# A change to a kernel

A Trainium2 kernel in Tile for eight cores. Each change is traced through the code before it is run; then its result is given, and at the end why.

## The inputs

From the reference program:

~~~python
kernel_name = 'mk_flamingo_gated_d2_seqx_r4_5016f5'
~~~

The reference program's inputs, by name, type and shape, before any split over the cores:

~~~text
x: bfloat16 [8, 256, 512]
ctx_2048: bfloat16 [8, 256, 512]
g_xattn: bfloat16 [2]
g_ffn: bfloat16 [2]
L0_xattn_Wh: bfloat16 [4, 128, 128]
L0_xattn_wg_w: bfloat16 [512, 512]
L0_xattn_wo_w: bfloat16 [512, 512]
L0_xattn_gn_gamma: bfloat16 [512]
L0_xattn_gn_beta: bfloat16 [512]
L0_ffn_W_up: bfloat16 [512, 512]
L0_ffn_W_down: bfloat16 [512, 512]
L0_ffn_W_gate: bfloat16 [8, 512]
L0_ffn_W_expert: bfloat16 [512, 512]
L1_ffn_w_gate: bfloat16 [512, 64]
L1_ffn_w_shared_up: bfloat16 [512, 256]
L1_ffn_w_shared_down: bfloat16 [128, 512]
L1_ffn_w_up: bfloat16 [64, 512, 128]
L1_ffn_w_down: bfloat16 [64, 64, 512]
~~~

## The kernel

This version passes the check below.

~~~python
from contextlib import ExitStack
import ml_dtypes
import numpy as np
import concourse.bass as bass
from concourse import mybir
BF = mybir.dt.bfloat16
HF = mybir.dt.float16
F32 = mybir.dt.float32
ALU = mybir.AluOpType
ACT = mybir.ActivationFunctionType
AX = mybir.AxisListType
NC8 = [list(range(8))]
D = 512
NE = 64
NPAIR = 33
GUARD_ENGINES = (mybir.EngineType.PE, mybir.EngineType.Activation, mybir.EngineType.DVE)
SC = float(1.0 / np.sqrt(32.0))
def input_shard_spec():
    return {"x": (None, ("core_a", "core_b", "hbm"), None)}
def _tables():
    S, H = 256, 4
    gam = 1.0 - 2.0 ** (-5.0 - np.arange(H, dtype=np.float64))
    idx = np.arange(S, dtype=np.float64)
    expo = idx[None, :] - idx[:, None]
    Dm = np.where(expo[None] <= 0, gam[:, None, None] ** expo[None], 0.0)
    Dn = Dm / np.sqrt(Dm.sum(-1))[:, None, :]
    Dn = Dn / np.sqrt(128.0)
    dn = np.zeros((8, 128, 256), np.float32)
    for c in range(8):
        dn[c] = Dn[:, 32 * c : 32 * c + 32, :].reshape(128, 256)
    pre = np.zeros((8, 4, 2, 8, 256), np.float32)
    b = np.arange(8)
    for c in range(8):
        for half in range(2):
            bp = 4 * half + np.arange(4)
            for R in range(8):
                m = (bp[:, None] < b[None, :]) | ((bp[:, None] == b[None, :]) & (R < c))
                pre[c, :, half, R, :] = np.repeat(m.astype(np.float32), 32, axis=1)
    p = np.arange(128)
    tri = ((p[:, None] < p[None, :]) & (p[:, None] // 32 == p[None, :] // 32)).astype(np.float32)
    bind = (p[:, None] // 32 == np.arange(4)[None, :]).astype(np.float32)
    return dn, pre, tri, bind
def kernel(tc, ins, outs):
    nc = tc.nc
    V, S, G, PE, SY = nc.vector, nc.scalar, nc.gpsimd, nc.tensor, nc.sync
    dn, pre, tri, bind = _tables()
    bf = ml_dtypes.bfloat16
    dn_d = nc.inline_tensor(dn, name="dn_tab")
    pre_d = nc.inline_tensor(pre.astype(bf), name="pre_tab")
    cst_d = nc.inline_tensor(np.concatenate([np.eye(128, dtype=np.float32), tri, bind], axis=1).astype(bf), name="cst_tab")
    idh_d = nc.inline_tensor(np.eye(128, dtype=np.float16), name="idh_tab")
    pid = nc.sync.partition_id()
    S.preload_act_table_set("exp_and_others")
    with ExitStack() as st:
        pool = st.enter_context(tc.sbuf_pool(name="sb", bufs=1))
        work = st.enter_context(tc.sbuf_pool(name="wk", bufs=2))
        ps = st.enter_context(tc.psum_pool(name="ps", bufs=2))
        psu = st.enter_context(tc.psum_pool(name="psu", bufs=4))
        acc = st.enter_context(tc.psum_pool(name="acc", bufs=1))
        dram = st.enter_context(tc.tile_pool(name="dr", bufs=1, space=bass.MemoryType.DRAM))
        stA = st.enter_context(ExitStack())
        pa_ = stA.enter_context(tc.sbuf_pool(name="sba", bufs=1))
        nbank = [0]
        def bank(dt=F32, n=512, name="bk"):
            nbank[0] += 1
            if nbank[0] % 3 == 0:
                return ps.tile([128, n], dt, name=name, tag="bk")
            return psu.tile([128, n], dt, name=name, tag="up")
        def small_bank(dt=F32, n=512, name="bk"):
            return ps.tile([128, n], dt, name=name, tag="bk")
        def big_bank(name):
            return psu.tile([128, 512], F32, name=name, tag="up")
        def evac2(out, in_, n):
            V.tensor_copy(out[:, 0 : n // 2], in_[:, 0 : n // 2])
            S.copy(out[:, n // 2 : n], in_[:, n // 2 : n])
        warm = pa_.tile([128, D], BF, name="warm")
        V.memset(warm[:], 0.0)
        def warm_up(n, src=None, out=None):
            lhsT = warm[:, 0:128] if src is None else ident
            src = warm[:] if src is None else src
            out = acc.tile([128, D], F32, name="pwarm", tag="y1")[:] if out is None else out
            for _ in range(n):
                PE.matmul(out=out, lhsT=lhsT, rhs=src, start=True, stop=True)
        cst = pool.tile([128, 260], BF, name="cst")
        idh = pool.tile([128, 128], HF, name="idh")
        xb = pa_.tile([128, 2, D], BF, name="xb")
        ctx = pa_.tile([128, 16, D], BF, name="ctx")
        wh = pa_.tile([128, 4, 128], BF, name="wh")
        wg = pa_.tile([128, 4, D], BF, name="wg")
        wo = pa_.tile([128, 4, D], BF, name="wo")
        wup = pa_.tile([128, 4, D], BF, name="wup")
        wdn = pa_.tile([128, 4, D], BF, name="wdn")
        wex = pa_.tile([128, 4, D], BF, name="wex")
        wgt = pa_.tile([8, D], BF, name="wgt")
        kz = pool.tile([128, 2, 4, D], BF, name="kz")
        cown = pool.tile([128, 2, D], BF, name="cown")
        dnm = pa_.tile([128, 256], F32, name="dnm")
        prem = pool.tile([4, 2, 8, 256], BF, name="prem")
        gam = pa_.tile([128, D], BF, name="gam")
        bet = pa_.tile([128, D], BF, name="bet")
        gates = pool.tile([128, 4], BF, name="gates")
        wgate1 = pool.tile([128, 4, NE], BF, name="wgate1")
        wsu = pool.tile([128, 4, 256], BF, name="wsu")
        wup1 = pool.tile([128, NE, 4, 128], BF, name="wup1")
        def ktile(w):
            return w[:, :].rearrange("(k p) d -> p k d", p=128)
        def bcast(v, n):
            return v[:].rearrange("(o n) -> o n", o=1).to_broadcast([128, n])
        SY.dma_start(out=xb[:], in_=ins["x"][:, :, :].rearrange("b j d -> (b j) d").rearrange("(t p) d -> p t d", p=128))
        SY.dma_start(out=idh[:], in_=idh_d[:, :])
        SY.dma_start(out=gates[:, 0:2], in_=bcast(ins["g_xattn"], 2))
        SY.dma_start(out=gates[:, 2:4], in_=bcast(ins["g_ffn"], 2))
        SY.dma_start(out=cst[:], in_=cst_d[:, :])
        SY.dma_start(out=wh[:], in_=ins["L0_xattn_Wh"][:, :, :].rearrange("h d e -> d h e"))
        cf = ins["ctx_2048"][:, :, :].rearrange("b s d -> (b s) d").rearrange("(q p) d -> p q d", p=128)
        for i in range(4):
            SY.dma_start(out=ctx[:, 4 * i : 4 * i + 4, :], in_=cf[:, 4 * i : 4 * i + 4, :])
        for T in range(2):
            SY.dma_start(out=cown[:, T, :], in_=ins["ctx_2048"][4 * T : 4 * T + 4, bass.ds(pid * 32, 32), :])
        SY.dma_start(out=dnm[:], in_=dn_d[bass.ds(pid, 1), :, :].rearrange("o p t -> (o p) t"))
        SY.dma_start(out=wg[:], in_=ktile(ins["L0_xattn_wg_w"]))
        SY.dma_start(out=gam[:], in_=bcast(ins["L0_xattn_gn_gamma"], D))
        SY.dma_start(out=bet[:], in_=bcast(ins["L0_xattn_gn_beta"], D))
        SY.dma_start(out=wo[:], in_=ktile(ins["L0_xattn_wo_w"]))
        SY.dma_start(out=wup[:], in_=ktile(ins["L0_ffn_W_up"]))
        SY.dma_start(out=wdn[:], in_=ktile(ins["L0_ffn_W_down"]))
        SY.dma_start(out=wex[:], in_=ktile(ins["L0_ffn_W_expert"]))
        SY.dma_start(out=wgt[:], in_=ins["L0_ffn_W_gate"][:, :])
        SY.dma_start(out=wgate1[:], in_=ins["L1_ffn_w_gate"][:, :].rearrange("(p k) e -> p k e", k=4))
        SY.dma_start(out=prem[:], in_=pre_d[bass.ds(pid, 1), :, :, :, :].rearrange("o b h r t -> (o b) h r t"))
        SY.dma_start(out=wsu[:], in_=ins["L1_ffn_w_shared_up"][:, :].rearrange("(p k) e -> p k e", k=4))
        upv = ins["L1_ffn_w_up"][:, :, :].rearrange("e (p k) h -> p e k h", k=4)
        for i in range(8):
            SY.dma_start(out=wup1[:, 8 * i : 8 * i + 8, :, :], in_=upv[:, 8 * i : 8 * i + 8, :, :])
        ident = cst[:, 0:128]
        trim = cst[:, 128:256]
        bindm = cst[:, 256:260]
        order = st.enter_context(ExitStack())
        order.enter_context(tc.manual_schedule(engines={mybir.EngineType.PE, mybir.EngineType.Activation, mybir.EngineType.DVE, mybir.EngineType.Pool}))
        nhalf = pool.tile([128, 2], F32, name="nhalf")
        G.memset(nhalf[:], -0.5)
        one4 = pool.tile([4, 1], BF, name="one4")
        G.memset(one4[:], 1.0)
        v1 = pool.tile([128, 4, 8, 33], BF, name="v1")
        G.memset(v1[:, :, :, 32:33], 1.0)
        warm_up(9)
        class Norm:
            def __init__(self, src, eps, name):
                self.src, self.eps = src, eps
                self.st6 = work.tile([128, 6], F32, name=name + "s")
                self.mv = work.tile([128, 2], F32, name=name + "m")
                self.rs = work.tile([128, 1], F32, name=name + "r")
            def stats(self):
                V.bn_stats(out=self.st6[:], in_=self.src)
            def rstd(self):
                V.bn_aggr(out=self.mv[:], in_=self.st6[:])
                V.tensor_scalar(out=self.rs[:], in0=self.mv[:, 1:2], scalar1=self.eps, scalar2=None, op0=ALU.add)
                G.tensor_tensor(out=self.rs[:], in0=self.rs[:], in1=nhalf[:, 0:1], op=ALU.pow)
            def apply(self, out):
                V.tensor_scalar(out=out, in0=self.src, scalar1=self.mv[:, 0:1], scalar2=self.rs[:], op0=ALU.subtract, op1=ALU.mult)
        def flip(src, bk, strided=False, name="ptt"):
            pt = bk(HF, 1024, name)
            for k in range(4):
                a = src[:, k::4] if strided else src[:, k * 128 : (k + 1) * 128]
                PE.transpose(out=pt[:, k * 128 : k * 128 + 128], in_=a, identity=idh[:])
            return pt
        def flat(t):
            return t.rearrange("p a b -> p (a b)")
        T2 = range(2)
        xT1 = pa_.tile([128, 2, 4, 128], HF, name="xT1")
        n1 = [Norm(xb[:, T, :], 1e-5, "l1") for T in T2]
        xn1 = [work.tile([128, D], HF, name="xn") for T in T2]
        for T in T2:
            n1[T].stats()
        for T in T2:
            n1[T].rstd()
        pw = bank(BF, 1024, "pw")
        whT = pa_.tile([128, 4, 128], BF, name="whT")
        for h in range(4):
            PE.transpose(out=pw[:, h * 128 : h * 128 + 128], in_=wh[:, h, :], identity=ident)
        S.copy(flat(whT[:]), pw[:, 0:512])
        for T in T2:
            n1[T].apply(xn1[T][:])
        pt = [flip(xn1[T], bank) for T in T2]
        pm = bank()
        mh = pa_.tile([128, 4, 128], BF, name="mh")
        for h in range(4):
            PE.matmul(out=pm[:, h * 128 : h * 128 + 128], lhsT=whT[:, h, :], rhs=whT[:, h, :], start=True, stop=True)
        evac2(flat(xT1[:, 0]), pt[0], 512)
        evac2(flat(mh[:]), pm, 512)
        evac2(flat(xT1[:, 1]), pt[1], 512)
        for T in T2:
            G.memset(kz[:, T], 0.0)
        for T in T2:
            for g4 in range(4):
                sl = slice(32 * g4, 32 * g4 + 32)
                G.tensor_copy(kz[sl, T, g4, :], cown[sl, T, :])
        ksq = [work.tile([128, D], BF, name="sq") for T in T2]
        for T in T2:
            G.tensor_tensor(out=ksq[T][:], in0=cown[:, T, :], in1=cown[:, T, :], op=ALU.mult)
        warm_up(4, flat(whT[:]))
        qT = pa_.tile([128, 4, 256], BF, name="qT")
        for T in T2:
            pq = bank()
            for h in range(4):
                PE.matmul(out=pq[:, h * 128 : h * 128 + 128], lhsT=mh[:, h, :], rhs=xT1[:, T, h, :], start=True, stop=True)
            V.tensor_copy(qT[:, 0:2, T * 128 : T * 128 + 128], pq[:, 0:256].rearrange("p (h t) -> p h t", h=2))
            S.copy(qT[:, 2:4, T * 128 : T * 128 + 128], pq[:, 256:512].rearrange("p (h t) -> p h t", h=2))
        ctxT = pa_.tile([128, 4, 8, 256], BF, name="ctxT")
        psc = acc.tile([128, 256], F32, name="psc", tag="y0")
        def scores(b):
            for h in range(4):
                PE.matmul(
                    out=psc[32 * h : 32 * h + 32, :], lhsT=qT[:, h, b * 32 : b * 32 + 32], rhs=ctxT[:, h, b, :],
                    start=b == 0, stop=b == 7, tile_position=(0, 32 * h),
                )
        for b in range(8):
            pt = bank(BF, 1024, "ptc")
            for h in range(4):
                for th in range(2):
                    PE.transpose(
                        out=pt[:, h * 256 + th * 128 : h * 256 + th * 128 + 128],
                        in_=ctx[:, 2 * b + th, h * 128 : h * 128 + 128], identity=ident,
                    )
            V.tensor_copy(ctxT[:, 0:2, b, :], pt[:, 0:512].rearrange("p (h t) -> p h t", h=2))
            S.copy(ctxT[:, 2:4, b, :], pt[:, 512:1024].rearrange("p (h t) -> p h t", h=2))
            if b < 3:
                warm_up(1, flat(xT1[:, 1]))
            if b > 1:
                scores(b - 2)
        scores(6)
        scores(7)
        am = pa_.tile([128, 256], F32, name="am")
        am1 = pa_.tile([128, 256], F32, name="am1")
        ab = pa_.tile([128, 256], BF, name="ab")
        V.tensor_tensor(out=am[:], in0=psc[:], in1=dnm[:], op=ALU.mult)
        V.tensor_scalar(out=am1[:], in0=am[:], scalar1=1.0, scalar2=None, op0=ALU.max)
        V.scalar_tensor_tensor(out=ab[:], in0=am[:], scalar=-1.0, in1=am1[:], op0=ALU.mult, op1=ALU.max)
        tg = pool.tile([128, 4], F32, name="tg")
        V.tensor_scalar(out=tg[:], in0=gates[:], scalar1=2.0, scalar2=80.0, op0=ALU.mult, op1=ALU.min)
        S.activation(out=tg[:], in_=tg[:], func=ACT.Exp)
        Wg_ = pa_.tile([128, 2, D], HF, name="Wg_")
        Wb_ = pa_.tile([128, 2, D], HF, name="Wb_")
        wr = [work.tile([128, D], HF, name="wr") for T in T2]
        for T in T2:
            pg = bank()
            for k in range(4):
                PE.matmul(out=pg[:], lhsT=xT1[:, T, k, :], rhs=wg[:, k, :], start=k == 0, stop=k == 3)
            S.activation(out=wr[T][:], in_=pg[:], func=ACT.Relu)
        pa = bank(BF, 1024, "pa")
        for th in range(2):
            PE.transpose(out=pa[:, th * 128 : th * 128 + 128], in_=ab[:, th * 128 : th * 128 + 128], identity=ident)
        aT = pa_.tile([128, 2, 128], BF, name="aT")
        V.tensor_copy(flat(aT[:]), pa[:, 0:256])
        V.tensor_scalar(out=tg[:], in0=tg[:], scalar1=1.0, scalar2=None, op0=ALU.add)
        V.reciprocal(out=tg[:], in_=tg[:])
        V.tensor_scalar(out=tg[:], in0=tg[:], scalar1=-2.0, scalar2=1.0, op0=ALU.mult, op1=ALU.add)
        V.tensor_tensor(out=Wg_[:, 0, :], in0=wr[0][:], in1=gam[:], op=ALU.mult)
        V.tensor_tensor(out=Wb_[:, 0, :], in0=wr[0][:], in1=bet[:], op=ALU.mult)
        oT = pa_.tile([128, 2, 4, 128], BF, name="oT")
        for T in T2:
            po = bank()
            for h in range(4):
                for b in range(4):
                    for th in range(2):
                        PE.matmul(
                            out=po[:, h * 128 + b * 32 : h * 128 + b * 32 + 32],
                            lhsT=ctx[:, 2 * (4 * T + b) + th, h * 128 : h * 128 + 128], rhs=aT[:, th, h * 32 : h * 32 + 32],
                            start=th == 0, stop=th == 1,
                        )
            evac2(oT[:, T].rearrange("p h t -> p (h t)"), po, 512)
        pOs = []
        for T in T2:
            pO = bank()
            pOs.append(pO)
            for h in range(4):
                PE.matmul(out=pO[:, h * 128 : h * 128 + 128], lhsT=oT[:, T, h, :], rhs=wh[:, h, :], start=True, stop=True)
        no = [Norm(pOs[T][:], 1e-3, "lo") for T in T2]
        for T in T2:
            no[T].stats()
            no[T].rstd()
        V.tensor_tensor(out=Wg_[:, 1, :], in0=wr[1][:], in1=gam[:], op=ALU.mult)
        V.tensor_tensor(out=Wb_[:, 1, :], in0=wr[1][:], in1=bet[:], op=ALU.mult)
        wupT = pa_.tile([128, 4, D], BF, name="wupT")
        wdnT = pa_.tile([128, 4, D], BF, name="wdnT")
        def flip_weight(src, dst, kk, eng):
            pt = bank(BF, 1024, "ptw")
            for k2 in range(2):
                for o in range(4):
                    PE.transpose(
                        out=pt[:, k2 * 512 + o * 128 : k2 * 512 + o * 128 + 128],
                        in_=src[:, o, (2 * kk + k2) * 128 : (2 * kk + k2) * 128 + 128], identity=ident,
                    )
            for k2 in range(2):
                (V.tensor_copy if eng[k2] == "V" else S.copy)(dst[:, 2 * kk + k2, :], pt[:, k2 * 512 : k2 * 512 + 512])
        flip_weight(wup, wupT, 0, "SS")
        flip_weight(wup, wupT, 1, "SS")
        zs, wys = [], []
        for T in T2:
            nmr = work.tile([128, 1], F32, name="nmr")
            V.scalar_tensor_tensor(out=nmr[:], in0=no[T].mv[:, 0:1], scalar=-1.0, in1=no[T].rs[:], op0=ALU.mult, op1=ALU.mult)
            z = work.tile([128, D], HF, name="z")
            S.activation(out=z[:], in_=pOs[T][:], func=ACT.Identity, scale=no[T].rs[:], bias=nmr[:])
            zs.append(z)
        for T in T2:
            wy = work.tile([128, D], HF, name="xn")
            V.tensor_tensor(out=zs[T][:], in0=zs[T][:], in1=Wg_[:, T, :], op=ALU.mult)
            V.tensor_tensor(out=wy[:], in0=zs[T][:], in1=Wb_[:, T, :], op=ALU.add)
            wys.append(wy)
        kmax = pool.tile([4, 2], F32, name="kmax")
        pns = []
        for T in T2:
            pns.append(bank())
            PE.matmul(out=pns[T][0:4, :], lhsT=bindm, rhs=ksq[T][:], start=True, stop=True)
            V.reduce_max(out=kmax[:, T : T + 1], in_=pns[T][0:4, :], axis=AX.X)
        flip_weight(wdn, wdnT, 0, "SS")
        warm_up(3, oT[:, 1].rearrange("p h t -> p (h t)"))
        wyT = pa_.tile([128, 2, 4, 128], HF, name="wyT")
        x1 = pa_.tile([128, 2, D], F32, name="x1")
        pt = [flip(wys[T], bank) for T in T2]
        for T in T2:
            evac2(wyT[:, T].rearrange("p k t -> p (k t)"), pt[T], 512)
        n2 = []
        for T in T2:
            p_ = bank()
            for k in range(4):
                PE.matmul(out=p_[:], lhsT=wyT[:, T, k, :], rhs=wo[:, k, :], start=k == 0, stop=k == 3)
            V.scalar_tensor_tensor(out=x1[:, T, :], in0=p_[:], scalar=tg[:, 0:1], in1=xb[:, T, :], op0=ALU.mult, op1=ALU.add)
            n2.append(Norm(x1[:, T, :], 1e-5, "l2"))
            n2[T].stats()
            n2[T].rstd()
        flip_weight(wdn, wdnT, 1, "SS")
        wgtT = pa_.tile([128, 4, 8], BF, name="wgtT")
        ptg = bank(BF, 1024, "ptg")
        for k in range(4):
            PE.transpose(out=ptg[:, k * 8 : k * 8 + 8], in_=wgt[:, k * 128 : k * 128 + 128], identity=ident[0:8, 0:8])
        S.copy(flat(wgtT[:]), ptg[:, 0:32])
        warm_up(4, wyT[:, 1].rearrange("p k t -> p (k t)"))
        xT2 = pa_.tile([128, 2, 4, 128], HF, name="xT2")
        uT = pa_.tile([128, 2, 4, 128], HF, name="uT")
        x2 = pool.tile([128, 2, D], F32, name="x2")
        qb = pool.tile([128, 2, D], HF, name="qb")
        xn2 = [work.tile([128, D], HF, name="xn") for T in T2]
        for T in T2:
            n2[T].apply(xn2[T][:])
        pt = [flip(xn2[0], bank)]
        warm_up(2, xn2[0][:])
        pt.append(flip(xn2[1], bank))
        for T in T2:
            evac2(xT2[:, T].rearrange("p k t -> p (k t)"), pt[T], 512)
        class Ffn:
            def __init__(self, T):
                self.T = T
            def logits(self):
                self.pl = bank()
                for k in range(4):
                    PE.matmul(out=self.pl[:, 0:8], lhsT=xT2[:, self.T, k, :], rhs=wgtT[:, k, :], start=k == 0, stop=k == 3)
            def top2(self):
                t8 = work.tile([128, 8], F32, name="t8")
                V.max(out=t8[:], in_=self.pl[:, 0:8])
                self.e2 = work.tile([128, 1], F32, name="e2")
                V.tensor_tensor(out=self.e2[:], in0=t8[:, 1:2], in1=t8[:, 0:1], op=ALU.subtract)
                S.activation(out=self.e2[:], in_=self.e2[:], func=ACT.Exp)
            def top2_sum(self):
                r1 = work.tile([128, 1], F32, name="r1")
                V.tensor_scalar(out=r1[:], in0=self.e2[:], scalar1=1.0, scalar2=None, op0=ALU.add)
                V.reciprocal(out=r1[:], in_=r1[:])
                self.rw = work.tile([128, 1], F32, name="rw")
                V.scalar_tensor_tensor(out=self.rw[:], in0=self.e2[:], scalar=r1[:], in1=r1[:], op0=ALU.mult, op1=ALU.add)
                V.tensor_tensor(out=self.rw[:], in0=self.rw[:], in1=tg[:, 2:3], op=ALU.mult)
            def up(self):
                self.pu = bank()
                for o in range(4):
                    for k in range(4):
                        PE.matmul(out=self.pu[:, o * 128 : o * 128 + 128], lhsT=wupT[:, k, o * 128 : o * 128 + 128], rhs=xT2[:, self.T, k, :], start=k == 0, stop=k == 3)
            def relu(self):
                ud = uT[:, self.T].rearrange("p k t -> p (k t)")
                V.tensor_scalar(out=ud[:, 0:256], in0=self.pu[:, 0:256], scalar1=0.0, scalar2=None, op0=ALU.max)
                S.activation(out=ud[:, 256:512], in_=self.pu[:, 256:512], func=ACT.Relu)
            def expert(self):
                self.pe = bank()
                for k in range(4):
                    PE.matmul(out=self.pe[:], lhsT=xT2[:, self.T, k, :], rhs=wex[:, k, :], start=k == 0, stop=k == 3)
            def add_expert(self):
                xs = x1[:, self.T, :]
                V.scalar_tensor_tensor(out=xs, in0=self.pe[:], scalar=self.rw[:], in1=xs, op0=ALU.mult, op1=ALU.add)
            def down(self):
                self.pd = bank()
                for k in range(4):
                    PE.matmul(out=self.pd[:], lhsT=uT[:, self.T, k, :], rhs=wdnT[:, k, :], start=k == 0, stop=k == 3)
            def add_down(self):
                V.scalar_tensor_tensor(out=x2[:, self.T, :], in0=self.pd[:], scalar=tg[:, 2:3], in1=x1[:, self.T, :], op0=ALU.mult, op1=ALU.add)
                self.n3 = Norm(x2[:, self.T, :], 1e-5, "l3")
                self.n3.stats()
                self.n3.rstd()
        f0, f1 = Ffn(0), Ffn(1)
        flags = pool.tile([1, 1], mybir.dt.int32, name="flags")
        class Bound:
            def __init__(self, T):
                self.T = T
            def square(self):
                self.sq = work.tile([128, D], BF, name="sq")
                V.tensor_tensor(out=self.sq[:], in0=qb[:, self.T, :], in1=qb[:, self.T, :], op=ALU.mult)
            def norms(self):
                self.pn = small_bank()
                PE.matmul(out=self.pn[0:4, :], lhsT=bindm, rhs=self.sq[:], start=True, stop=True)
            def product(self):
                qm = work.tile([4, 1], F32, name="qm")
                V.reduce_max(out=qm[:], in_=self.pn[0:4, :], axis=AX.X)
                self.pr = work.tile([4, 1], BF, name="prd")
                V.tensor_tensor(out=self.pr[:], in0=qm[:], in1=kmax[:, self.T : self.T + 1], op=ALU.mult)
        def flag(bounds):
            pf = small_bank()
            for n_, b in enumerate(bounds):
                PE.matmul(out=pf[0:1, 0:1], lhsT=b.pr[:], rhs=one4[:], start=n_ == 0, stop=n_ == len(bounds) - 1)
            V.tensor_scalar(out=flags[:], in0=pf[0:1, 0:1], scalar1=4900.0 * 32.0, scalar2=None, op0=ALU.is_gt)
        b0, b1 = Bound(0), Bound(1)
        f0.logits()
        f0.up()
        f0.top2()
        f0.expert()
        f0.relu()
        f0.down()
        f0.top2_sum()
        f0.add_expert()
        f1.logits()
        f1.up()
        f0.add_down()
        f1.top2()
        f1.relu()
        f1.expert()
        f1.down()
        f0.n3.apply(qb[:, 0, :])
        f1.top2_sum()
        f1.add_expert()
        f1.add_down()
        b0.square()
        stA.close()
        pb_ = st.enter_context(tc.sbuf_pool(name="sbb", bufs=1, reuse_waits="tile"))
        pTs = [pb_.tile([128, 4, D], BF, name="pT%d" % i) for i in T2]
        rT = pb_.tile([128, 2, 2, 4, 128], HF, name="rT")
        x3 = x2
        xT4 = pb_.tile([128, 2, 4, 128], HF, name="xT4")
        every = [pb_.tile([4, 8, NE], BF, name="every%d" % T) for T in T2]
        wdn1 = pb_.tile([128, NPAIR, D], BF, name="wdn1")
        gt = [pb_.tile([128, 32, 128], BF, name="gt%d" % T) for T in T2]
        hT = [pb_.tile([128, NPAIR, 128], BF, name="hT%d" % T) for T in T2]
        SY.dma_start(out=wdn1[:, 32, :], in_=ins["L1_ffn_w_shared_down"][:, :])
        dnv = ins["L1_ffn_w_down"][:, :, :].rearrange("(j e2) h d -> (e2 h) j d", e2=2)
        for i in range(4):
            SY.dma_start(out=wdn1[:, 8 * i : 8 * i + 8, :], in_=dnv[:, 8 * i : 8 * i + 8, :])
        ptv = small_bank(BF, 1024, "ptv")
        for k in range(4):
            for T in T2:
                PE.transpose(out=ptv[:, k * 256 + T * 128 : k * 256 + T * 128 + 128], in_=cown[:, T, k * 128 : k * 128 + 128], identity=ident)
        for k in range(4):
            V.tensor_copy(v1[:, k, :, 0:32], ptv[:, k * 256 : k * 256 + 256].rearrange("p (g c) -> p g c", g=8))
        def normalise(T, pr):
            for i in range(2):
                prv = pr[i][:, 0:264].rearrange("p (m c) -> p m c", c=33)
                rc = work.tile([128, 8], F32, name="rc")
                V.reciprocal(out=rc[:], in_=prv[:, :, 32])
                V.tensor_tensor(
                    out=rT[:, 0, T, 2 * i : 2 * i + 2, :].rearrange("p m (g c) -> p (m g) c", c=32), in0=prv[:, :, 0:32],
                    in1=rc[:].rearrange("p (m o) -> p m o", o=1).to_broadcast([128, 8, 32]), op=ALU.mult,
                )
        def pr_banks():
            return [acc.tile([128, 512], F32, name="pr%d" % i, tag="y%d" % i) for i in T2]
        def weighted(T, g4, pT, pr):
            for mt in range(4):
                o = (mt % 2) * 132 + g4 * 33
                for nt in range(4):
                    PE.matmul(out=pr[mt // 2][:, o : o + 33], lhsT=pT[:, nt, mt * 128 : mt * 128 + 128], rhs=v1[:, nt, 4 * T + g4, :], start=nt == 0, stop=nt == 3)
        def attend_true_max(q):
            T, g4 = q // 4, q % 4
            pq, pr = small_bank(), small_bank()
            pT, nmb = hT[0][:, 0:16, :].rearrange("p (n a) b -> p n (a b)", n=4), gt[1]
            kzq = kz[:].rearrange("p t g n -> p (t g) n")
            v1q = v1[:]
            mx = work.tile([128, 1], F32, name="mx", bufs=1)
            rc = work.tile([128, 4], F32, name="rcs", bufs=1)
            qs = qb[:, bass.ds(T, 1), :].rearrange("p o m -> p (o m)")
            ks = kzq[:, bass.ds(q, 1), :].rearrange("p o n -> p (o n)")
            for mt in range(4):
                PE.matmul(out=pq[:], lhsT=qb[:, bass.ds(T, 1), mt * 128 : mt * 128 + 128].rearrange("p o m -> p (o m)"), rhs=ks, start=True, stop=True)
                V.reduce_max(out=mx[:], in_=pq[:], axis=AX.X)
                V.tensor_scalar(out=mx[:], in0=mx[:], scalar1=-1.0, scalar2=None, op0=ALU.mult)
                V.tensor_copy(nmb[:, mt, :], mx[:].to_broadcast([128, 128]))
            for nt in range(4):
                PE.matmul(out=pq[:], lhsT=kzq[:, bass.ds(q, 1), nt * 128 : nt * 128 + 128].rearrange("p o n -> p (o n)"), rhs=qs, start=True, stop=False)
                for mt in range(4):
                    PE.matmul(out=pq[:, mt * 128 : mt * 128 + 128], lhsT=nmb[:, mt, :], rhs=ident, start=False, stop=mt == 3)
                S.activation(out=pT[:, nt, :], in_=pq[:], func=ACT.Exp, scale=SC)
            for mt in range(4):
                for nt in range(4):
                    PE.matmul(out=pr[:, mt * 33 : mt * 33 + 33], lhsT=pT[:, nt, mt * 128 : mt * 128 + 128], rhs=v1q[:, nt, bass.ds(q, 1), :].rearrange("p o c -> p (o c)"), start=nt == 0, stop=nt == 3)
            prv = pr[:, 0:132].rearrange("p (m c) -> p m c", c=33)
            V.reciprocal(out=rc[:], in_=prv[:, :, 32])
            V.tensor_tensor(
                out=rT[:, 1, bass.ds(T, 1), :, bass.ds(g4 * 32, 32)].rearrange("p o m c -> p (o m) c"), in0=prv[:, :, 0:32],
                in1=rc[:].rearrange("p (m o) -> p m o", o=1).to_broadcast([128, 4, 32]), op=ALU.mult,
            )
        def guard():
            rv = nc.values_load(flags[0:1, 0:1], engines=mybir.ALL_ENGINES, min_val=0, max_val=1)
            with tc.If(rv > 0):
                with tc.For_i(0, 8) as q:
                    attend_true_max(q)
            return rv
        pks, prs = {}, {}
        def qk(i):
            T, g4, nt = i // 16, i // 4 % 4, i % 4
            pks[i] = big_bank("pk")
            PE.matmul(out=pks[i][:], lhsT=kz[:, T, g4, nt * 128 : nt * 128 + 128], rhs=qb[:, T, :], start=True, stop=True)
        def exp(i):
            S.activation(out=pTs[i // 4 % 2][:, i % 4, :], in_=pks.pop(i)[:], func=ACT.Exp, scale=SC)
        def pv(q):
            T, g4 = q // 4, q % 4
            if g4 == 0:
                prs[T] = pr_banks()
            weighted(T, g4, pTs[q % 2], prs[T])
        class Tail:
            def __init__(self, T):
                self.T = T
            def residual(self):
                T = self.T
                pt = small_bank(HF, 1024, "ptr")
                for mt in range(4):
                    PE.transpose(out=pt[:, mt * 128 : mt * 128 + 128], in_=rT[:, bass.ds(self.slot, 1), T, mt, :].rearrange("p o m -> p (o m)"), identity=idh[:])
                V.scalar_tensor_tensor(out=x3[:, T, :], in0=pt[:, 0:512], scalar=tg[:, 1:2], in1=x2[:, T, :], op0=ALU.mult, op1=ALU.add)
                n4 = Norm(x3[:, T, :], 1e-5, "l4")
                n4.stats()
                n4.rstd()
                self.xn4 = work.tile([128, D], HF, name="xn")
                n4.apply(self.xn4[:])
            def flip(self):
                pt = flip(self.xn4, small_bank, strided=True)
                evac2(xT4[:, self.T].rearrange("p k t -> p (k t)"), pt, 512)
        class Routing:
            def __init__(self, T):
                self.T = T
            def select(self):
                pl = small_bank()
                for k in range(4):
                    PE.matmul(out=pl[:, 0:NE], lhsT=xT4[:, self.T, k, :], rhs=wgate1[:, k, :], start=k == 0, stop=k == 3)
                self.lgt = work.tile([128, NE], F32, name="lgt")
                V.tensor_copy(self.lgt[:], pl[:, 0:NE])
                m8 = work.tile([128, 8], F32, name="m8")
                self.sel = work.tile([128, NE], BF, name="sel")
                V.max(out=m8[:], in_=self.lgt[:])
                V.tensor_scalar(out=self.sel[:], in0=self.lgt[:], scalar1=m8[:, 5:6], scalar2=None, op0=ALU.is_ge)
            def counts(self):
                T = self.T
                pc = small_bank()
                PE.matmul(out=pc[0:4, 0:NE], lhsT=bindm, rhs=self.sel[:], start=True, stop=True)
                cnt = work.tile([4, NE], BF, name="cnt")
                V.tensor_copy(cnt[:], pc[0:4, 0:NE])
                with tc.collective(replica_groups=NC8, shared_outs=[every[T][:]], sems=1) as cc:
                    (recv,) = cc.sems
                    cc.remote_dma_broadcast_einops(every[T][:], cnt[:], remote_sem=recv, repeat="R p f -> S p R f")
                    cc.wait_inc(recv, 16, acquire=[every[T][:]])
            def weights(self, tanh_):
                self.sg = sg = work.tile([128, NE], F32, name="sg")
                if tanh_:
                    S.activation(out=sg[:], in_=self.lgt[:], func=ACT.Tanh, scale=0.5)
                    V.scalar_tensor_tensor(out=sg[:], in0=sg[:], scalar=1.0, in1=self.sel[:], op0=ALU.add, op1=ALU.mult)
                else:
                    S.activation(out=sg[:], in_=self.lgt[:], func=ACT.Exp, scale=-1.0)
                    V.tensor_scalar(out=sg[:], in0=sg[:], scalar1=1.0, scalar2=None, op0=ALU.add)
                    V.reciprocal(out=sg[:], in_=sg[:])
                    V.tensor_tensor(out=sg[:], in0=sg[:], in1=self.sel[:], op=ALU.mult)
                sw = work.tile([128, 1], F32, name="sw")
                V.reduce_sum(out=sw[:], in_=sg[:], axis=AX.X)
                V.reciprocal(out=sw[:], in_=sw[:])
                V.tensor_scalar(out=sg[:], in0=sg[:], scalar1=sw[:], scalar2=None, op0=ALU.mult)
            def places(self):
                T = self.T
                pp = small_bank()
                PE.matmul(out=pp[:, 0:NE], lhsT=trim, rhs=self.sel[:], start=True, stop=False)
                for half in range(T + 1):
                    for R in range(8):
                        PE.matmul(
                            out=pp[:, 0:NE], lhsT=prem[:, half, R, T * 128 : T * 128 + 128], rhs=every[half][:, R, :],
                            start=False, stop=half == T and R == 7,
                        )
                self.wt = work.tile([128, NE], BF, name="wt")
                V.scalar_tensor_tensor(out=self.wt[:], in0=pp[:, 0:NE], scalar=256.0, in1=self.sg[:], op0=ALU.is_lt, op1=ALU.mult)
            def spread(self):
                T = self.T
                pt = small_bank(BF, 1024, "ptw2")
                PE.transpose(out=pt[0:NE, 0:128], in_=self.wt[:], identity=ident)
                wT = work.tile([NE, 128], BF, name="wT")
                V.tensor_copy(wT[:], pt[0:NE, 0:128])
                wTd = dram.tile([NE, 128], BF, name="wTd%d" % T)
                SY.dma_start(out=wTd[:], in_=wT[:])
                wTv = wTd[:].rearrange("(j e2) t -> e2 j t", e2=2)
                for q in range(2):
                    for e2_ in range(2):
                        SY.dma_start(
                            out=gt[T][64 * e2_ : 64 * e2_ + 64, 16 * q : 16 * q + 16, :],
                            in_=wTv[e2_ : e2_ + 1, 16 * q : 16 * q + 16, :].to_broadcast([64, 16, 128]),
                        )
        pend = []
        def flush(n):
            while len(pend) > n:
                hs, g_, v_, lo, w_ = pend.pop(0)
                sgt = work.tile([128, 512], BF, name="sgt")
                S.activation(out=sgt[lo, 0:w_], in_=g_, func=ACT.Silu)
                V.tensor_tensor(out=hs, in0=sgt[lo, 0:w_], in1=v_, op=ALU.mult)
        def up_shared(T):
            pu = big_bank("pu")
            for half in range(2):
                for k in range(4):
                    PE.matmul(out=pu[:, half * 128 : half * 128 + 128], lhsT=wsu[:, k, 128 * half : 128 * half + 128], rhs=xT4[:, T, k, :], start=k == 0, stop=k == 3)
            pend.append((hT[T][:, 32, :], pu[:, 128:256], pu[:, 0:128], slice(0, 128), 128))
        def up_half(T, jj, par):
            lo = slice(64 * par, 64 * par + 64)
            pu = big_bank("pu")
            for a in range(4):
                e = 2 * (4 * jj + a) + par
                for k in range(4):
                    PE.matmul(out=pu[:, a * 128 : a * 128 + 128], lhsT=wup1[:, e, k, :], rhs=xT4[:, T, k, :], start=k == 0, stop=k == 3)
            pend.append((flat(hT[T][lo, 4 * jj : 4 * jj + 4, :]), pu[0:64, :], pu[64:128, :], lo, 512))
        def up_block(T, jj):
            for par in range(2):
                up_half(T, jj, par)
                flush(0)
        def gate_block(T, jj):
            hs = flat(hT[T][:, 4 * jj : 4 * jj + 4, :])
            G.tensor_tensor(out=hs, in0=hs, in1=flat(gt[T][:, 4 * jj : 4 * jj + 4, :]), op=ALU.mult)
        ov = outs[0][:, :, :].rearrange("(t b) (r j) d -> t b j r d", t=2, r=8)
        def moe_down(T, cuts):
            py = acc.tile([128, D], F32, name="py", tag="y%d" % T)
            for c0, c1 in cuts:
                for n_, j in enumerate([32] + list(range(32))):
                    PE.matmul(out=py[:, c0:c1], lhsT=hT[T][:, j, :], rhs=wdn1[:, j, c0:c1], start=n_ == 0, stop=n_ == 32)
                w_ = c1 - c0
                yo = pb_.tile([128, w_], BF, name="yo%d_%d" % (T, c0))
                fin = pb_.tile([128, 8, w_], BF, name="fin%d_%d" % (T, c0))
                V.scalar_tensor_tensor(out=yo[:], in0=py[:, c0:c1], scalar=tg[:, 3:4], in1=x3[:, T, c0:c1], op0=ALU.mult, op1=ALU.add)
                with tc.collective(replica_groups=NC8, shared_outs=[fin[:]], sems=1) as cc:
                    (recv,) = cc.sems
                    cc.remote_dma_broadcast_einops(fin[:], yo[:], remote_sem=recv, repeat="R p f -> S p R f")
                    cc.wait_inc(recv, 16, acquire=[fin[:]])
                for b in range(4):
                    (S if T and b % 2 else SY).dma_start(out=ov[T, b, :, :, c0:c1], in_=fin[32 * b : 32 * b + 32, :, :])
        t0, t1, r0, r1 = Tail(0), Tail(1), Routing(0), Routing(1)
        for i in range(4):
            qk(i)
        def step(i):
            exp(i)
            if i + 4 < 32:
                qk(i + 4)
            if i % 4 == 0 and i:
                pv(i // 4 - 1)
        step(0)
        step(1)
        f1.n3.apply(qb[:, 1, :])
        b1.square()
        step(2)
        b0.norms()
        b0.product()
        step(3)
        step(4)
        step(5)
        b1.norms()
        b1.product()
        step(6)
        step(7)
        step(8)
        flag([b0, b1])
        step(9)
        step(10)
        t0.slot = t1.slot = guard()
        for i in range(11, 17):
            step(i)
        normalise(0, prs[0])
        step(17)
        step(18)
        t0.residual()
        for i in range(19, 25):
            step(i)
        t0.flip()
        step(25)
        step(26)
        r0.select()
        step(27)
        r0.weights(False)
        for i in range(28, 32):
            step(i)
        r0.counts()
        up_half(0, 0, 0)
        pv(7)
        normalise(1, prs[1])
        up_half(0, 0, 1)
        flush(1)
        t1.residual()
        up_half(0, 1, 0)
        flush(1)
        up_half(0, 1, 1)
        flush(1)
        up_half(0, 2, 0)
        flush(1)
        r0.places()
        up_half(0, 2, 1)
        flush(1)
        t1.flip()
        r0.spread()
        up_half(0, 3, 0)
        flush(1)
        r1.select()
        up_half(0, 3, 1)
        flush(1)
        r1.counts()
        up_shared(0)
        flush(0)
        r1.weights(True)
        for jj in range(4, 7):
            up_block(0, jj)
        for jj in range(4):
            gate_block(0, jj)
        r1.places()
        up_block(0, 7)
        r1.spread()
        up_shared(1)
        flush(0)
        for jj in range(4, 8):
            gate_block(0, jj)
        for jj in range(4):
            up_block(1, jj)
        for jj in range(4):
            gate_block(1, jj)
        moe_down(0, [(0, D)])
        for jj in range(4, 8):
            up_block(1, jj)
            gate_block(1, jj)
        moe_down(1, [(0, D // 2), (D // 2, D)])
~~~

## The check

Each version is built for the chip and then run in the instruction-level simulator with its race detector on. The run must end, and the outputs must be finite and agree with the reference within bounds. A version can fail by a data race, a semaphore race, a deadlock, NaN or inf, wrong values, a read of memory that it has not written, or a refusal by the build. The simulator fills memory that was never written with NaN and refuses most reads of bytes that still belong to an earlier tile. Tile gives a tile its slot at its first write; tiles of one tag take their slots in the order in which the code first writes them, while other ready work may be reordered; a deadlock over slots is found when the kernel is built.

## Change 1, to the kernel above

~~~diff
--- before.py
+++ after.py
@@ -242,11 +242,15 @@
         Wg_ = pa_.tile([128, 2, D], HF, name="Wg_")
         Wb_ = pa_.tile([128, 2, D], HF, name="Wb_")
         wr = [work.tile([128, D], HF, name="wr") for T in T2]
-        for T in T2:
+        def gate_matmul(T):
             pg = bank()
             for k in range(4):
                 PE.matmul(out=pg[:], lhsT=xT1[:, T, k, :], rhs=wg[:, k, :], start=k == 0, stop=k == 3)
             S.activation(out=wr[T][:], in_=pg[:], func=ACT.Relu)
+        def gate_fold(T):
+            V.tensor_tensor(out=Wg_[:, T, :], in0=wr[T][:], in1=gam[:], op=ALU.mult)
+            V.tensor_tensor(out=Wb_[:, T, :], in0=wr[T][:], in1=bet[:], op=ALU.mult)
+        gate_matmul(0)
         pa = bank(BF, 1024, "pa")
         for th in range(2):
             PE.transpose(out=pa[:, th * 128 : th * 128 + 128], in_=ab[:, th * 128 : th * 128 + 128], identity=ident)
@@ -255,8 +259,7 @@
         V.tensor_scalar(out=tg[:], in0=tg[:], scalar1=1.0, scalar2=None, op0=ALU.add)
         V.reciprocal(out=tg[:], in_=tg[:])
         V.tensor_scalar(out=tg[:], in0=tg[:], scalar1=-2.0, scalar2=1.0, op0=ALU.mult, op1=ALU.add)
-        V.tensor_tensor(out=Wg_[:, 0, :], in0=wr[0][:], in1=gam[:], op=ALU.mult)
-        V.tensor_tensor(out=Wb_[:, 0, :], in0=wr[0][:], in1=bet[:], op=ALU.mult)
+        gate_fold(0)
         oT = pa_.tile([128, 2, 4, 128], BF, name="oT")
         for T in T2:
             po = bank()
@@ -276,11 +279,14 @@
             for h in range(4):
                 PE.matmul(out=pO[:, h * 128 : h * 128 + 128], lhsT=oT[:, T, h, :], rhs=wh[:, h, :], start=True, stop=True)
         no = [Norm(pOs[T][:], 1e-3, "lo") for T in T2]
-        for T in T2:
-            no[T].stats()
-            no[T].rstd()
-        V.tensor_tensor(out=Wg_[:, 1, :], in0=wr[1][:], in1=gam[:], op=ALU.mult)
-        V.tensor_tensor(out=Wb_[:, 1, :], in0=wr[1][:], in1=bet[:], op=ALU.mult)
+        nmrs = [work.tile([128, 1], F32, name="nmr") for T in T2]
+        def shift(T):
+            V.scalar_tensor_tensor(out=nmrs[T][:], in0=no[T].mv[:, 0:1], scalar=-1.0, in1=no[T].rs[:], op0=ALU.mult, op1=ALU.mult)
+        no[0].stats()
+        no[0].rstd()
+        no[1].stats()
+        shift(0)
+        no[1].rstd()
         wupT = pa_.tile([128, 4, D], BF, name="wupT")
         wdnT = pa_.tile([128, 4, D], BF, name="wdnT")
         def flip_weight(src, dst, kk, eng):
@@ -291,63 +297,84 @@
                         out=pt[:, k2 * 512 + o * 128 : k2 * 512 + o * 128 + 128],
                         in_=src[:, o, (2 * kk + k2) * 128 : (2 * kk + k2) * 128 + 128], identity=ident,
                     )
+            late.append((dst[:, 2 * kk : 2 * kk + 2, :], pt))
+            if eng:
+                evac_weight(eng)
+        late = []
+        def evac_weight(eng):
+            dst, pt = late.pop()
             for k2 in range(2):
-                (V.tensor_copy if eng[k2] == "V" else S.copy)(dst[:, 2 * kk + k2, :], pt[:, k2 * 512 : k2 * 512 + 512])
+                (V.tensor_copy if eng[k2] == "V" else S.copy)(dst[:, k2, :], pt[:, k2 * 512 : k2 * 512 + 512])
+        gate_matmul(1)
         flip_weight(wup, wupT, 0, "SS")
-        flip_weight(wup, wupT, 1, "SS")
+        gate_fold(1)
+        shift(1)
+        flip_weight(wup, wupT, 1, "")
         zs, wys = [], []
         for T in T2:
-            nmr = work.tile([128, 1], F32, name="nmr")
-            V.scalar_tensor_tensor(out=nmr[:], in0=no[T].mv[:, 0:1], scalar=-1.0, in1=no[T].rs[:], op0=ALU.mult, op1=ALU.mult)
             z = work.tile([128, D], HF, name="z")
-            S.activation(out=z[:], in_=pOs[T][:], func=ACT.Identity, scale=no[T].rs[:], bias=nmr[:])
+            S.activation(out=z[:], in_=pOs[T][:], func=ACT.Identity, scale=no[T].rs[:], bias=nmrs[T][:])
             zs.append(z)
-        for T in T2:
-            wy = work.tile([128, D], HF, name="xn")
-            V.tensor_tensor(out=zs[T][:], in0=zs[T][:], in1=Wg_[:, T, :], op=ALU.mult)
-            V.tensor_tensor(out=wy[:], in0=zs[T][:], in1=Wb_[:, T, :], op=ALU.add)
-            wys.append(wy)
+            wys.append(work.tile([128, D], HF, name="xn"))
+        evac_weight("SS")
         kmax = pool.tile([4, 2], F32, name="kmax")
         pns = []
         for T in T2:
             pns.append(bank())
             PE.matmul(out=pns[T][0:4, :], lhsT=bindm, rhs=ksq[T][:], start=True, stop=True)
-            V.reduce_max(out=kmax[:, T : T + 1], in_=pns[T][0:4, :], axis=AX.X)
-        flip_weight(wdn, wdnT, 0, "SS")
-        warm_up(3, oT[:, 1].rearrange("p h t -> p (h t)"))
+        warm_up(5, oT[:, 1].rearrange("p h t -> p (h t)"))
         wyT = pa_.tile([128, 2, 4, 128], HF, name="wyT")
         x1 = pa_.tile([128, 2, D], F32, name="x1")
-        pt = [flip(wys[T], bank) for T in T2]
-        for T in T2:
-            evac2(wyT[:, T].rearrange("p k t -> p (k t)"), pt[T], 512)
-        n2 = []
-        for T in T2:
-            p_ = bank()
+        V.tensor_tensor(out=zs[0][:], in0=zs[0][:], in1=Wg_[:, 0, :], op=ALU.mult)
+        V.tensor_tensor(out=wys[0][:], in0=zs[0][:], in1=Wb_[:, 0, :], op=ALU.add)
+        pt0 = flip(wys[0], bank)
+        V.tensor_tensor(out=zs[1][:], in0=zs[1][:], in1=Wg_[:, 1, :], op=ALU.mult)
+        evac2(wyT[:, 0].rearrange("p k t -> p (k t)"), pt0, 512)
+        V.tensor_tensor(out=wys[1][:], in0=zs[1][:], in1=Wb_[:, 1, :], op=ALU.add)
+        n2 = [Norm(x1[:, T, :], 1e-5, "l2") for T in T2]
+        p_ = [bank(), None]
+        def out_proj(T):
             for k in range(4):
-                PE.matmul(out=p_[:], lhsT=wyT[:, T, k, :], rhs=wo[:, k, :], start=k == 0, stop=k == 3)
-            V.scalar_tensor_tensor(out=x1[:, T, :], in0=p_[:], scalar=tg[:, 0:1], in1=xb[:, T, :], op0=ALU.mult, op1=ALU.add)
-            n2.append(Norm(x1[:, T, :], 1e-5, "l2"))
-            n2[T].stats()
-            n2[T].rstd()
+                PE.matmul(out=p_[T][:], lhsT=wyT[:, T, k, :], rhs=wo[:, k, :], start=k == 0, stop=k == 3)
+        def add_out(T):
+            V.scalar_tensor_tensor(out=x1[:, T, :], in0=p_[T][:], scalar=tg[:, 0:1], in1=xb[:, T, :], op0=ALU.mult, op1=ALU.add)
+        xn2 = [work.tile([128, D], HF, name="xn") for T in T2]
+        out_proj(0)
+        pt1 = flip(wys[1], bank)
+        evac2(wyT[:, 1].rearrange("p k t -> p (k t)"), pt1, 512)
+        p_[1] = bank()
+        out_proj(1)
+        for T in T2:
+            V.reduce_max(out=kmax[:, T : T + 1], in_=pns[T][0:4, :], axis=AX.X)
+        add_out(0)
+        n2[0].stats()
+        n2[0].rstd()
+        add_out(1)
+        n2[0].apply(xn2[0][:])
+        n2[1].stats()
+        n2[1].rstd()
+        flip_weight(wdn, wdnT, 0, "SS")
         flip_weight(wdn, wdnT, 1, "SS")
         wgtT = pa_.tile([128, 4, 8], BF, name="wgtT")
         ptg = bank(BF, 1024, "ptg")
         for k in range(4):
             PE.transpose(out=ptg[:, k * 8 : k * 8 + 8], in_=wgt[:, k * 128 : k * 128 + 128], identity=ident[0:8, 0:8])
         S.copy(flat(wgtT[:]), ptg[:, 0:32])
-        warm_up(4, wyT[:, 1].rearrange("p k t -> p (k t)"))
+        ptv = bank(BF, 1024, "ptv")
+        for k in range(4):
+            for T in T2:
+                PE.transpose(out=ptv[:, k * 256 + T * 128 : k * 256 + T * 128 + 128], in_=cown[:, T, k * 128 : k * 128 + 128], identity=ident)
+        for k in range(4):
+            S.copy(v1[:, k, :, 0:32], ptv[:, k * 256 : k * 256 + 256].rearrange("p (g c) -> p g c", g=8))
+        warm_up(3, wyT[:, 1].rearrange("p k t -> p (k t)"))
         xT2 = pa_.tile([128, 2, 4, 128], HF, name="xT2")
         uT = pa_.tile([128, 2, 4, 128], HF, name="uT")
         x2 = pool.tile([128, 2, D], F32, name="x2")
         qb = pool.tile([128, 2, D], HF, name="qb")
-        xn2 = [work.tile([128, D], HF, name="xn") for T in T2]
-        for T in T2:
-            n2[T].apply(xn2[T][:])
         pt = [flip(xn2[0], bank)]
         warm_up(2, xn2[0][:])
-        pt.append(flip(xn2[1], bank))
-        for T in T2:
-            evac2(xT2[:, T].rearrange("p k t -> p (k t)"), pt[T], 512)
+        evac2(xT2[:, 0].rearrange("p k t -> p (k t)"), pt[0], 512)
+        n2[1].apply(xn2[1][:])
         class Ffn:
             def __init__(self, T):
                 self.T = T
@@ -384,8 +411,8 @@
             def add_expert(self):
                 xs = x1[:, self.T, :]
                 V.scalar_tensor_tensor(out=xs, in0=self.pe[:], scalar=self.rw[:], in1=xs, op0=ALU.mult, op1=ALU.add)
-            def down(self):
-                self.pd = bank()
+            def down(self, bk):
+                self.pd = bk()
                 for k in range(4):
                     PE.matmul(out=self.pd[:], lhsT=uT[:, self.T, k, :], rhs=wdnT[:, k, :], start=k == 0, stop=k == 3)
             def add_down(self):
@@ -414,23 +441,32 @@
             for n_, b in enumerate(bounds):
                 PE.matmul(out=pf[0:1, 0:1], lhsT=b.pr[:], rhs=one4[:], start=n_ == 0, stop=n_ == len(bounds) - 1)
             V.tensor_scalar(out=flags[:], in0=pf[0:1, 0:1], scalar1=4900.0 * 32.0, scalar2=None, op0=ALU.is_gt)
+        pks, prs = {}, {}
+        def qk(i):
+            T, g4, nt = i // 16, i // 4 % 4, i % 4
+            pks[i] = big_bank("pk")
+            PE.matmul(out=pks[i][:], lhsT=kz[:, T, g4, nt * 128 : nt * 128 + 128], rhs=qb[:, T, :], start=True, stop=True)
         b0, b1 = Bound(0), Bound(1)
         f0.logits()
         f0.up()
         f0.top2()
         f0.expert()
         f0.relu()
-        f0.down()
+        pt.append(flip(xn2[1], bank))
+        f0.down(bank)
         f0.top2_sum()
         f0.add_expert()
+        evac2(xT2[:, 1].rearrange("p k t -> p (k t)"), pt[1], 512)
         f1.logits()
         f1.up()
         f0.add_down()
         f1.top2()
         f1.relu()
         f1.expert()
-        f1.down()
         f0.n3.apply(qb[:, 0, :])
+        for i in range(4):
+            qk(i)
+        f1.down(small_bank)
         f1.top2_sum()
         f1.add_expert()
         f1.add_down()
@@ -449,12 +485,6 @@
         dnv = ins["L1_ffn_w_down"][:, :, :].rearrange("(j e2) h d -> (e2 h) j d", e2=2)
         for i in range(4):
             SY.dma_start(out=wdn1[:, 8 * i : 8 * i + 8, :], in_=dnv[:, 8 * i : 8 * i + 8, :])
-        ptv = small_bank(BF, 1024, "ptv")
-        for k in range(4):
-            for T in T2:
-                PE.transpose(out=ptv[:, k * 256 + T * 128 : k * 256 + T * 128 + 128], in_=cown[:, T, k * 128 : k * 128 + 128], identity=ident)
-        for k in range(4):
-            V.tensor_copy(v1[:, k, :, 0:32], ptv[:, k * 256 : k * 256 + 256].rearrange("p (g c) -> p g c", g=8))
         def normalise(T, pr):
             for i in range(2):
                 prv = pr[i][:, 0:264].rearrange("p (m c) -> p m c", c=33)
@@ -506,11 +536,6 @@
                 with tc.For_i(0, 8) as q:
                     attend_true_max(q)
             return rv
-        pks, prs = {}, {}
-        def qk(i):
-            T, g4, nt = i // 16, i // 4 % 4, i % 4
-            pks[i] = big_bank("pk")
-            PE.matmul(out=pks[i][:], lhsT=kz[:, T, g4, nt * 128 : nt * 128 + 128], rhs=qb[:, T, :], start=True, stop=True)
         def exp(i):
             S.activation(out=pTs[i // 4 % 2][:, i % 4, :], in_=pks.pop(i)[:], func=ACT.Exp, scale=SC)
         def pv(q):
@@ -534,7 +559,7 @@
                 n4.apply(self.xn4[:])
             def flip(self):
                 pt = flip(self.xn4, small_bank, strided=True)
-                evac2(xT4[:, self.T].rearrange("p k t -> p (k t)"), pt, 512)
+                V.tensor_copy(xT4[:, self.T].rearrange("p k t -> p (k t)"), pt[:, 0:512])
         class Routing:
             def __init__(self, T):
                 self.T = T
@@ -629,8 +654,8 @@
             G.tensor_tensor(out=hs, in0=hs, in1=flat(gt[T][:, 4 * jj : 4 * jj + 4, :]), op=ALU.mult)
         ov = outs[0][:, :, :].rearrange("(t b) (r j) d -> t b j r d", t=2, r=8)
         def moe_down(T, cuts):
-            py = acc.tile([128, D], F32, name="py", tag="y%d" % T)
-            for c0, c1 in cuts:
+            for n_cut, (c0, c1) in enumerate(cuts):
+                py = acc.tile([128, D], F32, name="py", tag="y%d" % ((T + n_cut) % 2))
                 for n_, j in enumerate([32] + list(range(32))):
                     PE.matmul(out=py[:, c0:c1], lhsT=hT[T][:, j, :], rhs=wdn1[:, j, c0:c1], start=n_ == 0, stop=n_ == 32)
                 w_ = c1 - c0
@@ -644,8 +669,6 @@
                 for b in range(4):
                     (S if T and b % 2 else SY).dma_start(out=ov[T, b, :, :, c0:c1], in_=fin[32 * b : 32 * b + 32, :, :])
         t0, t1, r0, r1 = Tail(0), Tail(1), Routing(0), Routing(1)
-        for i in range(4):
-            qk(i)
         def step(i):
             exp(i)
             if i + 4 < 32:
@@ -677,20 +700,20 @@
         step(17)
         step(18)
         t0.residual()
-        for i in range(19, 25):
+        for i in range(19, 27):
             step(i)
         t0.flip()
-        step(25)
-        step(26)
+        step(27)
+        step(28)
         r0.select()
-        step(27)
+        step(29)
         r0.weights(False)
-        for i in range(28, 32):
-            step(i)
-        r0.counts()
+        step(30)
+        step(31)
         up_half(0, 0, 0)
         pv(7)
         normalise(1, prs[1])
+        r0.counts()
         up_half(0, 0, 1)
         flush(1)
         t1.residual()
@@ -733,4 +756,4 @@
         for jj in range(4, 8):
             up_block(1, jj)
             gate_block(1, jj)
-        moe_down(1, [(0, D // 2), (D // 2, D)])
+        moe_down(1, [(0, 256), (256, 384), (384, 512)])
~~~

### Trace

1. Hunks in order.
- `gate_matmul(T)`/`gate_fold(T)`: the T=1 projection into `pg` moves behind `pO`; touches `wr`, `Wg_`, `Wb_` and the `bank()` count.
- `nmrs`, `shift`: the negated means are formed earlier.
- `flip_weight` with `late`: the copy out of `pt` can be deferred.
- z/wy: V work split per T; the `kmax` reductions move behind `out_proj(1)`; `p_`, `n2`, `xn2` are created ahead.
- `ptv` moves from `small_bank` to `bank()`, and its copies from V to S.
- `flip(xn2[1])` moves into the FFN; `down(bk)`; `qk(0..3)` move ahead of `f1.down`.
- `Tail.flip` uses one V copy.
- `moe_down`: `py` per cut on alternating tags y0/y1; T=1 gets three cuts.
- Steps 19–31, `r0.select` and `r0.counts` are reordered.

2. PSUM budget: `bk` 2 + `up` 4 + y0 + y1 = 8 banks, unchanged. The new sequence shifts which tag each `bank()` gets. Counting: pw 1, flips 2–3, pm 4, pq 5–6, ptc 7–14, pg0 15 (bk), pa 16, po 17 and 18 (bk), pO 19–20, pg1 21 (bk), wup 22 and 23, pns0 24 (bk), pns1 25, pt0 26, p_[0] 27 (bk), pt1 28, p_[1] 29, wdn 30 (bk) and 31, ptg 32, ptv 33 (bk), xn2[0] flip 34, pl 35, pu 36 (bk), pe 37, xn2[1] flip 38, pd 39 (bk), then f1: pl 40, pu 41, pe 42 (bk). Numbers not marked from 16 on are `up`.

3. Can `up` deadlock around the deferred `wup` copy? At 23 the live tiles are pO0, pO1, wup0, wup1: four of four. pns1 (25) needs one of them back. S runs relu of pg1, the two wup0 copies, z0, z1, then `evac_weight("SS")`; none of these needs pns1. z1 needs `shift(1)`, which V issues after `gate_fold(1)`, which needs only `wr[1]` from the relu. Whichever tile leaves first, 25 proceeds. pt0 (26), pt1 (28) and p_[1] (29) find pO1, wup0 and wup1 released by the same S stream even if slots are taken in rotation. No cycle.

4. `pns` now live long: both wait for `reduce_max` after `out_proj(1)`. Is a tile needed before that blocked? bk: pns0 holds one slot, p_[0] takes the one left by pg1. The next bk is wdn0 (30), issued on PE after `out_proj(1)`. V reaches `reduce_max` after the evacuations of pt0 and pt1, which need only earlier PE work. up: pns1 plus pt0, pt1, p_[1] is four exactly, and wdn1 comes after the reductions. Closed by `flip_weight(wdn, wdnT, 0, "SS")` standing behind the V block. `p_ = [bank(), None]` calls `tile()` early, but the slot is given at first write, and no bk tile is written between.

5. The FFN part. pu (36) takes wdn0's slot, pd (39) ptv's, freed by S copies queued earlier. up at 38: pt[0] and pl have been read; pe 37 lives until `add_expert`. V's stream is evac xT2[0], `n2[1].apply`, top2, relu, top2_sum, add_expert, evac xT2[1]: the flip on PE waits for the apply only. PE's next, `f0.down`, waits for `relu`. `f1.logits` follows `evac2(xT2[:, 1]...)`, so xT2[1] has a writer before its reader.

6. `qk(0..3)` take all four `up` slots while f1 is unfinished. Released by then: pl 40 by `f1.top2`, pu 41 by `f1.relu`, pe 37 and flip 38 earlier; all V/S instructions precede `f0.n3.apply` or do not depend on the qks. `f1.down(small_bank)` needs a bk slot: pe1 (42) holds one until `f1.add_expert`, pd (39) was released by `f0.add_down`. That suffices. Had `f1.down` used `up`, PE would have sat behind `exp(0)`; `small_bank` avoids it. `b0.norms` later gets pe1's slot, freed by `add_expert` ahead of it on V.

7. `stA.close()` after this: `exp(0)` writes `pTs[0]` over bytes of `pa_`, under `reuse_waits="tile"`. Last users of that pool are `f1.down` (PE) and `f1.add_down` (V); neither waits on an exp. qk reads `kz` and `qb`, both from `pool`. No old byte is read, no cycle.

8. Names. `late = []` is set before the first call of `flip_weight`; each append meets one pop, and "" leaves wup1 for the single later `evac_weight("SS")`, with `dst[:, k2, :]` on the two-row slice [128, 2, 512]. wupT[2:4] is thus written before `f0.up`. `pks, prs` is defined before `qk(0)`, and the second definition is removed, so entries survive to `exp`.

9. `work` tags with two slots. `xn`: xn1 ×2, wys ×2, xn2 ×2, xn4 ×2 in write order. xn2[0] needs wys[0]'s flip, xn2[1] needs wys[1]'s: both earlier on PE than what waits for them. xn4[0] needs xn2[0], last read by `warm_up(2, xn2[0][:])`. `nmr`, `l2*`, `wr`: two each. `sq`: ksq[0] is released by the pns matmul before `b0.square`.

10. Norm order: `shift(0)` reads `no[0].rs`, written by G's pow; the wait is across engines and tracked by Tile. `n2[0].apply` stands behind `n2[0].rstd()`, and x1[:, 1] is written by `add_out(1)` before `n2[1].stats()`.

11. S.copy from `ptv` to v1: ScalarE reads bf16 from PSUM at 2-byte alignment legally, as the Trainium skill's PSUM page states; output is SBUF. Columns 0:32 are written here and column 32 by `G.memset`, before `pv(0)` in step 4. ptv is 1024 bf16 = 2048 B, one bank.

12. Attention order: pv(3) at step 16, normalise(0), pv(4) at step 20 takes y0/y1 after it. xT4[0] is complete after step 26, read by `r0.select` after 28. `r0.counts` uses `sel`, and `r0.places`, the only early reader of `every[0]`, still follows. `up_half(0,0,0)` follows step 31, when all pk are consumed.

13. `moe_down`: T=0 uses y0; T=1 uses y1, y0, y1. Cut 1 waits for V's read of T=0's py, cut 2 for cut 0's; V issues these without needing the later matmuls. Each group has its own `start=True` and only its columns are read, so the Trainium skill's bank-wide clearing of bits harms no open group. SBUF: fin 4096+2048+2048 = 8192 B per partition, as before (2×4096); yo 512+256+256 = 1024 B as before. Cuts 0–256, 256–384, 384–512 cover all columns, with distinct names. One more collective with `sems=1`; how its semaphores are allotted is not printed, but each has its own `fin` and `recv`, in identical order on every core.

14. Weighing: no fault found. The riskiest access is the four `qk` banks taken before f1's down projection, closed by `f1.down(small_bank)` with pd's slot free. The residual doubt is the sixth collective and the long-lived pns banks. Forecast: it should pass.

Verdict before the run: it passes the check (chance of passing: 83 in 100).

### Result

The version passed the check.

## Why change 1 passed

A near version deadlocked:

~~~text
concourse.bass_interp.DeadlockException: Deadlock detected!
Tile bk_794 (needed by I-795, InstMatmult from kernel.py::417) is waiting for a slot of tag 'up' of pool 'psu' (bufs=4); all of that tag's slots are held by pk_786, pk_788, pk_790, pk_792.
If the tiles on a line above must be live at the same time, raise bufs= for their tag or give some of them another tag.
Core 0, ins I-796, InstMatmult from kernel.py::417 deadlocked waiting for instruction I-795, InstMatmult from kernel.py::417 to start in instruction I-796
Core 0, ins I-797, InstMatmult from kernel.py::417 deadlocked waiting for instruction I-796, InstMatmult from kernel.py::417 to start in instruction I-797
[cut]
~~~

From that version to this one:

~~~diff
--- before.py
+++ after.py
@@ -412,6 +412,6 @@
                 xs = x1[:, self.T, :]
                 V.scalar_tensor_tensor(out=xs, in0=self.pe[:], scalar=self.rw[:], in1=xs, op0=ALU.mult, op1=ALU.add)
-            def down(self):
-                self.pd = bank()
+            def down(self, bk):
+                self.pd = bk()
                 for k in range(4):
                     PE.matmul(out=self.pd[:], lhsT=uT[:, self.T, k, :], rhs=wdnT[:, k, :], start=k == 0, stop=k == 3)
@@ -454,5 +454,5 @@
         f0.relu()
         pt.append(flip(xn2[1], bank))
-        f0.down()
+        f0.down(bank)
         f0.top2_sum()
         f0.add_expert()
@@ -467,5 +467,5 @@
         for i in range(4):
             qk(i)
-        f1.down()
+        f1.down(small_bank)
         f1.top2_sum()
         f1.add_expert()
~~~

The riskiest place is the early `for i in range(4): qk(i)`. `big_bank("pk")` takes all four slots of tag `up`, and each `pk` is released only after its `exp(i)`. The next bank on the tensor engine, that of `f1.down`, must therefore come from elsewhere.

In the near version `down` called `bank()`. Counting the calls, that one is number 43, which is not a multiple of 3, so it fell to `up`. The message says so: `bk_794` waits for tag `up`, held by `pk_786`, `pk_788`, `pk_790` and `pk_792`. The rule comes from the message and the pool line `bufs=4`: a fifth live tile needs a release.

The printed part of the message does not name why no `pk` leaves. `exp(0)` writes `pTs[0]`, in a pool opened after `stA.close()`. Likely that pool's space had been held by tiles of `pa_`, which `f1.down` and `f1.add_down` still use, so that `exp(0)` waits for the matmul that waits for its bank.

The line that keeps this version right is `f1.down(small_bank)`. Its bank takes the `bk` slot of `f0`'s `pd` (call 39), freed by `f0.add_down`, which comes before the `qk` loop and waits for no `exp`. `pe` of `f1` (call 42) holds the other `bk` slot.

On a chip. No chip run of this version is shown, and a pass in the simulator leaves that open.

The trace in hindsight. Step 6 decided it: four `qk` banks fill `up`, and `small_bank` avoids waiting behind `exp(0)`. The near run confirms it. It did not join this to step 7's pool reuse, the likely reason why `exp(0)` cannot release a bank.

Step 5 is false about `pl` in "pt[0] and pl have been read". The flip at call 38 waits for `n2[1].apply`, which V issues before `f0.top2`, so `pl` may be unread. `pt[0]` (call 34) has been read, since `f0.logits` needs all of `xT2[:, 0]`. Only calls 35 and 37 can still hold slots, so call 38 finds one free.

The other counts hold, including 42 calls of `bank()` (the 43rd exists only in the near version), six collectives and 8192 bytes of `fin` for T=1. Step 7's reuse waits and step 13's semaphore allotment rested on unprinted builder behaviour. The pass settles both doubts of step 14 for the simulator.

To carry over. When matmuls that fill every slot of a PSUM tag move ahead of another matmul on the same engine, count which tag that matmul's bank falls to. Then check that the slot's release does not depend, through the tiles' readers or a reopened pool, on that matmul.
